# A change to a kernel

A Trainium2 kernel in raw Bass. Each change is traced through the code before it is run; then its result is given, and at the end why.

## The inputs

From the reference program:

~~~python
kernel_name = 'mk_prb_d2_jaxref_r4_91a37f'
~~~

The reference program's inputs, by name, type and shape:

~~~text
L0_attn_x: float32 [1, 4096, 256]
L0_attn_Wq: float32 [1024, 256]
L0_attn_Wk: float32 [1024, 256]
L0_attn_Wv: float32 [1024, 256]
L0_attn_Wo: float32 [256, 1024]
L0_attn_Wg: float32 [16, 256]
L0_attn_Wb: float32 [16, 256]
L0_attn_cq_w: float32 [1024, 1, 4]
L0_attn_cq_b: float32 [1024]
L0_attn_ck_w: float32 [1024, 1, 4]
L0_attn_ck_b: float32 [1024]
L0_attn_cv_w: float32 [1024, 1, 4]
L0_attn_cv_b: float32 [1024]
L0_ffn_router_w: float32 [16, 256]
L0_ffn_router_bias: float32 [16]
L0_ffn_up_proj: float32 [16, 256, 128]
L0_ffn_gate_proj: float32 [16, 256, 128]
L0_ffn_down_proj: float32 [16, 128, 256]
L0_ffn_sh_gate: float32 [256, 256]
L0_ffn_sh_up: float32 [256, 256]
L0_ffn_sh_down: float32 [256, 256]
L1_attn_Wq: float32 [256, 256]
L1_attn_bq: float32 [256]
L1_attn_Wk: float32 [256, 256]
L1_attn_bk: float32 [256]
L1_attn_Wv: float32 [256, 256]
L1_attn_bv: float32 [256]
L1_attn_Wo: float32 [256, 256]
L1_attn_bo: float32 [256]
L1_ffn_router_prob: float32 [4, 512, 4]
L1_ffn_norm_w: float32 [256]
L1_ffn_norm_b: float32 [256]
L1_ffn_q_w: float32 [256, 256]
L1_ffn_q_b: float32 [256]
L1_ffn_k_w: float32 [256, 256]
L1_ffn_k_b: float32 [256]
L1_ffn_v_w: float32 [256, 256]
L1_ffn_v_b: float32 [256]
L1_ffn_o_w: float32 [256, 256]
L1_ffn_o_b: float32 [256]
~~~

## The kernel

This version passes the check below. Parts that the changes do not touch are left out, as marked.

~~~python
from contextlib import ExitStack
import numpy as np
import concourse.bass as bass
from concourse import mybir
F32 = mybir.dt.float32
F16 = mybir.dt.float16
U32 = mybir.dt.uint32
ALU = mybir.AluOpType
ACT = mybir.ActivationFunctionType
AX = mybir.AxisListType
P = 128
T = 4096
D = 256
KC = D // P
NT = T // P
BLK = 512
NB = T // BLK
H0, KD = 16, 64
NPAIR = H0 * KD // P
C = 64
# ... lines 21 to 24 left out
NE, HID = 16, 128
# ... lines 26 to 30 left out
HF = 8
DF = D // HF
EX = 4
EPS = 1e-5
QK_SCALE = 32.0
SCORE_SCALE = D ** -0.5 / QK_SCALE ** 2
CONST_COLS = {}
def shape_constants():
    p = np.arange(P)
    half, s = p // C, p % C
# ... lines 41 to 72 left out
    at = 0
# ... lines 74 to 81 left out
def spread(ap, shape):
    return ap.to_broadcast(shape)
def looped(nc, eng, count):
    return nc.Fori(0, count, engines=[eng.engine], hint_back_edge=True)
def wait_apart(eng, g, *waits):
    values = [eng.to_reg(value) for _, value in waits]
    eng.wait_ge(g.const_in, 16)
    for (sem, _), value in zip(waits, values):
        eng.wait_ge(sem, value)
def wait_each(eng, *waits):
    for sem, value in waits:
        eng.wait_ge(sem, value)
def phase_norm_router(nc, g, ctx):
    def sb(name, shape, dt=F32):
        return ctx.enter_context(nc.sbuf_tensor(name, shape, dt))
    def ps(name, shape):
        return ctx.enter_context(nc.psum_tensor(name, shape, F32))
    sems = []
    def sem(name):
        sems.append(ctx.enter_context(nc.semaphore(name)))
        return sems[-1]
# ... lines 103 to 111 left out
    GATES = 2 * NPAIR
# ... lines 113 to 123 left out
    both = sb("both", [P, NT, NE])
# ... lines 125 to 154 left out
    xt_d, stage_d, kept_d, lin_d, z_d = (sem(s) for s in ("xt_d", "stage_d", "kept_d", "lin_d", "z_d"))
# ... lines 156 to 158 left out
        sem(s) for s in ("tile_sum_d", "tile_sum_s", "sum_before_d", "n_tok_d", "n_tok_s", "above_d", "n_tile_d", "n_tile_b_d"))
    last_tile_d, last_tile_s, done_by_d, owner_d, owner_s, slot_mm, picked_d, slot_d, slot_s = (
        sem(s) for s in ("last_tile_d", "last_tile_s", "done_by_d", "owner_d", "owner_s", "slot_mm", "picked_d", "slot_d", "slot_s"))
# ... lines 162 to 192 left out
    def _(dve):
# ... lines 194 to 202 left out
        def normalise(i, odd, uses):
            dve.wait_ge(rstd_d, i + 1)
            if not isinstance(uses, int) or uses > 0:
                dve.wait_ge(rows_out[odd], uses * 16)
            for r in range(G):
                v.tensor_scalar(xn[:, odd, r, :], x_all[:, bass.ds(i * G + r, 1), :].rearrange("p a d -> p (a d)"),
                                mean_var[:, r, 0:1], rstd[:, r:r + 1], ALU.subtract, ALU.mult).then_inc(xn_d, 1)
# ... lines 210 to 302 left out
        po = nc.gpsimd
# ... lines 304 to 319 left out
    def _(act):
        a = nc.scalar
        def stage(i, odd):
# ... lines 323 to 331 left out
            for q in range(P // C):
                for h in range(2):
                    at = NE + h * GATES
# ... lines 335 to 356 left out
        te = nc.tensor
# ... lines 358 to 405 left out
def phase_projections(nc, g, ctx):
    def sb(name, shape, dt=F32):
        return ctx.enter_context(nc.sbuf_tensor(name, shape, dt))
    sems = []
    def sem(name):
        sems.append(ctx.enter_context(nc.semaphore(name)))
        return sems[-1]
# ... lines 413 to 415 left out
    RING = 4
# ... lines 417 to 434 left out
    conv_in, scaled, cleared, zero_d, tiny_d, slots_out = sem("conv_in"), sem("scaled"), sem("cleared"), sem("zero"), sem("tiny"), sem("slots_out")
# ... lines 436 to 470 left out
        te = nc.tensor
# ... lines 472 to 562 left out
        po = nc.gpsimd
# ... lines 564 to 566 left out
def phase_delta(nc, g, ctx):
    def sb(name, shape, dt=F32):
        return ctx.enter_context(nc.sbuf_tensor(name, shape, dt))
    def ps(name, banks=1):
        return ctx.enter_context(nc.psum_tensor(name, [P, NPAIR, banks * C], F32))
    sems = []
    def sem(name):
        sems.append(ctx.enter_context(nc.semaphore("d_" + name)))
        return sems[-1]
# ... lines 576 to 594 left out
    both = [sb(f"both{x}", [P, NPAIR, 2 * C]) for x in range(2)]
# ... lines 596 to 609 left out
    p_o, p_u, p_kq = ps("pd_o"), ps("pd_u"), ps("pd_kq", 2)
# ... lines 611 to 615 left out
    wo_in, cleared = sem("wo_in"), sem("cleared")
    old_d, res_d, ress_d, w_d, u_d, o_d, ocp_d = (sem(s) for s in ("old", "res", "ress", "w", "u", "o", "ocp"))
# ... lines 618 to 622 left out
    first_d, turn_d, step_d, last_d, upmm_d, up_d = (sem2(s) for s in ("first", "turn", "step", "last", "upmm", "up"))
# ... lines 624 to 656 left out
        for it in range(-2, LAST + 1):
# ... lines 658 to 660 left out
    def _(sp):
        def load_sums(dst, n, swapped, done):
            for x in range(2):
                for h in range(2):
                    half = 1 - h if swapped else h
# ... lines 666 to 704 left out
    def _(pe):
        te = nc.tensor
        def product(p, h, out, to, lhs, rhs, start=True, stop=True, shared=False):
# ... lines 708 to 730 left out
        def keys(n, x):
# ... lines 732 to 1139 left out
        po = nc.gpsimd
# ... lines 1141 to 1221 left out
def phase_experts(nc, g, ctx):
    def sb(name, shape, dt=F32):
        return ctx.enter_context(nc.sbuf_tensor(name, shape, dt))
    sems = []
    def sem(name):
        sems.append(ctx.enter_context(nc.semaphore("e_" + name)))
        return sems[-1]
    RING = 8
    LEAD = RING - 2
    SUB = BLK // P
# ... lines 1232 to 1241 left out
    banks = [ctx.enter_context(nc.psum_tensor(f"e_bank{n}", [P, BLK], F32)) for n in range(8)]
# ... lines 1243 to 1249 left out
        sem(n) for n in ("xt", "xtc", "gu", "tanh", "silu", "glu", "ht", "htc", "dn", "y"))
# ... lines 1251 to 1280 left out
        te = nc.tensor
# ... lines 1282 to 1370 left out
    def _(dve):
# ... lines 1372 to 1392 left out
        def one(x, gu, h, dn):
            if gu is not None:
                act_n = act_h[:, gu % 2, :]
                dve.wait_ge(tanh_d, gu + 1)
                v.scalar_tensor_tensor(act_n, act_n, 1.0, p_gu[gu % 2][:, 0:HID], ALU.add, ALU.mult).then_inc(silu_d, 1)
# ... lines 1398 to 1400 left out
                v.tensor_tensor(hidden[:, gu % 2, :], act_n, p_gu[gu % 2][:, HID:2 * HID], ALU.mult).then_inc(glu_d, 1)
# ... lines 1402 to 1407 left out
def phase_second_norm(nc, g, ctx):
    def sb(name, shape, dt=F32):
        return ctx.enter_context(nc.sbuf_tensor(name, shape, dt))
    def ps(name):
        return ctx.enter_context(nc.psum_tensor(name, [P, 512], F32))
    sems = []
    def sem(name):
        sems.append(ctx.enter_context(nc.semaphore("s_" + name)))
        return sems[-1]
# ... lines 1417 to 1425 left out
    base = sb("base", [P, 2, D])
# ... lines 1427 to 1449 left out
    zeros = sb("zeros", [P, BLK], F16)
# ... lines 1451 to 1453 left out
    cleared = sem("cleared")
    x_d = [sem(f"x_in{r}") for r in range(2)]
    routed_in = [sem(f"routed_in{r}") for r in range(2)]
    half_d, routed_d, x1_d, st1_d, mv1_d, ve1_d, rs1_d, xn1_d, st2_d, mv2_d, ve2_d, rs2_d, z_d = (
        sem(n) for n in ("half", "routed", "x1", "st1", "mv1", "ve1", "rs1", "xn1", "st2", "mv2", "ve2", "rs2", "z"))
    xnt_d, xns_d, zt_d, zs_d, kv_d, q_d, qk_d, v_d = (sem(n) for n in ("xnt", "xns", "zt", "zs", "kv", "q", "qk", "v"))
    kpre_d, vone_d, kmin_d, kexp_d, kf_d, sum_d, acc_d, qmin_d, qmax_d, qexp_d, qf_d = (
        sem(n) for n in ("kpre", "vone", "kmin", "kexp", "kf", "sum", "acc", "qmin", "qmax", "qexp", "qf"))
    f_d, hi_d, rest_d, lo_d, vout_d, base_d = (sem(n) for n in ("f", "hi", "rest", "lo", "vout", "base"))
# ... lines 1463 to 1466 left out
    TILES = NT // EX
# ... lines 1468 to 1473 left out
    def steps(engine, one):
        def fixed(s):
            return Tile(s, s % 2, s // 2) if 0 <= s < NT else None
        for s in range(4):
            one(fixed(s + 1), fixed(s), fixed(s - 1), fixed(s - 2), fixed(s - 3))
        with looped(nc, engine, NT // 2 - 3) as i:
# ... lines 1480 to 1482 left out
        for s in range(NT - 2, NT + 3):
            one(fixed(s + 1), fixed(s), fixed(s - 1), fixed(s - 2), fixed(s - 3))
    block = ctx.enter_context(nc.Block())
    @block.sync
    def _(sp):
        rows = "(c p) n -> p c n"
        for dst, src in ((kv_w[:], g.given["lin_kv_t"].rearrange(rows, p=P)), (q_w[:], g.given["lin_q_t"].rearrange(rows, p=P)),
                         (qk_w[:], g.given["nest_qk_t"].rearrange(rows, p=P)), (v_w[:], g.given["nest_v_t"].rearrange(rows, p=P)),
                         (kv_b[:], g.given["lin_kv_b"].partition_broadcast(P)), (v_b[:], g.given["nest_v_b"].partition_broadcast(P)),
                         (q_b[:], g.given["lin_q_b"][:, :]), (qk_b[:], g.given["nest_qk_b"][:, :]), (norm_wb[:], g.given["norm_wb"][:, :, :])):
            sp.dma_start(dst, src).then_inc(w_in, 16)
        sp.wait_ge(cleared, 3)
        for n in (0, 1, NQK, NQK + 1):
            sp.dma_start(g.parts_d[n, :, T:], zeros[:]).then_inc(pad_out, 16)
        def load(n):
            sp.wait_ge(half_d, n.free)
            sp.dma_start(x_in[:, n.r, :], g.given["x"][bass.ds(n.t * P, P), :]).then_inc(x_d[n.r], 16)
        def one(ahead, a, b, c, d):
            if ahead is not None:
                load(ahead)
            if b is not None:
                wait_apart(sp, g, (base_d, b.t + 1))
                sp.dma_start(g.base_d[bass.ds(b.t * P, P), :], base[:, b.r, :]).then_inc(base_out[b.r], 16)
            if d is not None:
                wait_apart(sp, g, (qf_d, d.t + 1))
                sp.dma_start(g.lin_q_d[:, :, bass.ds(d.t * P, P)].rearrange("c p t -> p c t"), q_feat[:, d.r]).then_inc(q_out[d.r], 16)
                wait_apart(sp, g, (lo_d, d.t + 1))
                sp.dma_start(g.parts_d[:, :, bass.ds(d.t * P, P)].rearrange("n p t -> p n t"),
# ... lines 1511 to 1514 left out
        for r in range(2):
            sp.wait_ge(base_out[r], 16 * NT // 2)
            sp.wait_ge(q_out[r], 16 * NT // 2)
            sp.wait_ge(parts_out[r], 16 * NT // 2)
    @block.gpsimd
    def _(pool):
# ... lines 1521 to 1527 stand in the diff
                pool.wait_ge(x1_d, t - 1)
            for k in range(TOPK):
                po.indirect_dma_start(share[:, r, k, :], None, g.y_d[:, :], bass.IndirectOffsetOnAxis(ap=g.slot[:, t, k:k + 1], axis=0)
                                      ).then_inc(routed_in[r], 16)
        fetch(0)
        def root(a, n, mv_d, ve_d, rs_d, used_d):
            r = a.r
            wait_apart(pool, g, (used_d, a.free), (mv_d, a.t + 1))
            po.tensor_scalar(var_eps[:, r, n:n + 1], mean_var[:, r, n, 1:2], EPS, None, ALU.add).then_inc(ve_d, 1)
            pool.wait_ge(ve_d, a.t + 1)
            po.tensor_tensor(rstd[:, r, n:n + 1], var_eps[:, r, n:n + 1], g.minus_half[:], ALU.pow).then_inc(rs_d, 1)
        def add_base(a):
            pool.wait_ge(base_out[a.r], a.uses * 16)
            pool.wait_ge(xn1_d, a.t + 1)
            po.tensor_tensor(base[:, a.r, :], x1[:, a.r, :], xn1[:, a.r, :], ALU.add).then_inc(base_d, 1)
        def query_features(c):
# ... lines 1544 to 1546 left out
            po.tensor_tensor(q_feat[:, c.r], q_max[:, c.r], q_min[:, c.r], ALU.add).then_inc(qf_d, 1)
# ... lines 1548 to 1551 left out
        for s in range(NT + 3):
            a, c, d = (Tile(t, t % 2, t // 2) if 0 <= t < NT else None for t in (s, s - 2, s - 3))
            if s + 1 < NT:
# ... lines 1555 to 1565 left out
    def _(pe):
        te = nc.tensor
# ... lines 1568 to 1607 left out
        def sums(d):
# ... lines 1609 to 1613 left out
            last.then_inc(sum_d, 1)
# ... lines 1615 to 1626 left out
    def _(act):
        a_ = nc.scalar
        act.wait_ge(ready, READY)
        def key_exp(n):
            act.wait_ge(kmin_d, n.t + 1)
            a_.activation(k_min[:, n.r, :], k_min[:, n.r, :], ACT.Exp).then_inc(kexp_d, 1)
        def query_exp(n):
            act.wait_ge(qmin_d, n.t * KC + KC)
            a_.activation(q_min[:, n.r], q_min[:, n.r], ACT.Exp).then_inc(qexp_d, 1)
        def keep_turned(b):
# ... lines 1637 to 1639 left out
            a_.activation(xn1_t[:, r], p_xn[:, 0:D].rearrange("p (c t) -> p c t", c=KC), ACT.Copy).then_inc(xns_d, 1)
            wait_apart(act, g, (qk_d, b.free), (zt_d, t + 1))
            for c in range(KC):
                last = a_.activation(z_t[:, r, c, :], p_z[:, c * P:(c + 1) * P], ACT.Identity,
                                     bias=norm_t[:, 1, c, bass.ds(t, 1)], scale=norm_t[:, 0, c, bass.ds(t, 1)])
            last.then_inc(zs_d, 1)
        def high(n):
# ... lines 1647 to 1654 left out
            a_.activation(qk_parts[:, r, 0], qk_f[:, r], ACT.Copy).then_inc(hi_d, 1)
        def low(d):
            act.wait_ge(rest_d, d.t + 1)
            a_.activation(qk_parts[:, d.r, 1], qk_rest[:, d.r], ACT.Copy).then_inc(lo_d, 1)
# ... lines 1659 to 1671 left out
    def _(dve):
        v = nc.vector
        dve.wait_ge(w_in, 16 * LOADS)
        dve.wait_ge(cleared, 3)
        keep = g.c("keep").rearrange("p (c e) -> p c e", c=KC)
        for n in range(2):
            for c in range(KC):
                for e in range(EX):
                    v.tensor_scalar(norm_t[:, n, c, e * TILES:(e + 1) * TILES], spread(keep[:, c, e:e + 1], [P, TILES]),
                                    norm_wb[:, c, n:n + 1], None, ALU.mult).then_inc(ready, 1)
        v.tensor_scalar(qk_b[:], qk_b[:], QK_SCALE, None, ALU.mult).then_inc(ready, 1)
        v.memset(g.kv_sum[:], 0.0).then_inc(acc_d, 1)
        def residual(a):
# ... lines 1685 to 1687 left out
            v.tensor_tensor(x1[:, r, :], x_in[:, r, :], g.attn_tok[:, bass.ds(t, 1), :].rearrange("p a d -> p (a d)"), ALU.add).then_inc(half_d, 1)
            dve.wait_ge(routed_in[r], a.uses * 32 + 32)
            for k, (done, ready) in enumerate(((half_d, routed_d), (routed_d, x1_d))):
                dve.wait_ge(done, t + 1)
                v.scalar_tensor_tensor(x1[:, r, :], share[:, r, k, :], g.weight[:, bass.ds(t, 1), k], x1[:, r, :], ALU.mult, ALU.add).then_inc(ready, 1)
# ... lines 1693 to 1696 left out
        def normed(a):
# ... lines 1698 to 1700 left out
            v.tensor_scalar(xn1[:, r, :], x1[:, r, :], mean_var[:, r, 0, 0:1], rstd[:, r, 0:1], ALU.subtract, ALU.mult).then_inc(xn1_d, 1)
# ... lines 1702 to 1705 left out
        def nested(a):
# ... lines 1707 to 1709 left out
            v.tensor_scalar(z[:, r, :], xn1[:, r, :], mean_var[:, r, 1, 0:1], rstd[:, r, 1:2], ALU.subtract, ALU.mult).then_inc(z_d, 1)
        def keys_values(n):
            t, r = n.t, n.r
            dve.wait_ge(sum_d, n.free)
            dve.wait_ge(kf_d, n.free)
            dve.wait_ge(kv_d, t + 1)
            v.tensor_tensor(k_pre[:, r, :], p_kv[:, 0:D], kv_b[:, 0:D], ALU.add).then_inc(kpre_d, 1)
            v.tensor_tensor(v_ones[:, r, :, 0:P], p_kv[:, D:].rearrange("p (c t) -> p c t", c=KC),
                            kv_b[:, D:].rearrange("p (c t) -> p c t", c=KC), ALU.add).then_inc(vone_d, 1)
            dve.wait_ge(kpre_d, t + 1)
            v.tensor_scalar(k_min[:, r, :], k_pre[:, r, :], 0.0, None, ALU.min).then_inc(kmin_d, 1)
        def queries(n):
# ... lines 1722 to 1724 left out
            for c in range(KC):
                v.tensor_scalar(q_min[:, r, c, :], p_q[:, c * P:(c + 1) * P], q_b[:, c:c + 1], 0.0, ALU.add, ALU.min).then_inc(qmin_d, 1)
                v.tensor_scalar(q_max[:, r, c, :], p_q[:, c * P:(c + 1) * P], q_b[:, c:c + 1], 0.0, ALU.add, ALU.max).then_inc(qmax_d, 1)
            dve.wait_ge(kexp_d, t + 1)
            v.scalar_tensor_tensor(k_feat[:, r, :], k_pre[:, r, :], 0.0, k_min[:, r, :], ALU.max, ALU.add).then_inc(kf_d, 1)
# ... lines 1730 to 1736 stand in the diff
            t = d.t
            dve.wait_ge(acc_d, t + 1)
            dve.wait_ge(sum_d, t + 1)
            v.tensor_tensor(g.kv_sum[:].rearrange("p c n -> p (c n)"), g.kv_sum[:].rearrange("p c n -> p (c n)"),
                            p_sum[:, 0:KC * (P + 1)], ALU.add).then_inc(acc_d, 1)
        def one(ahead, a, b, c, d):
# ... lines 1743 to 1750 left out
            if c is not None:
                queries(c)
            if a is not None:
                nested(a)
            if c is not None:
                values(c)
        steps(dve, one)
def phase_attention(nc, g, ctx):
    def sb(name, shape, dt=F32):
        return ctx.enter_context(nc.sbuf_tensor(name, shape, dt))
    sems = []
    def sem(name):
        sems.append(ctx.enter_context(nc.semaphore("a_" + name)))
        return sems[-1]
    HP = HF // 2
    NKT = T // P
    KB = T // BLK
    SUB = BLK // P
    ROW = 3 * DF
# ... lines 1770 to 1777 stand in the diff
    ROW_AT = (ROW, ROW - DF)
# ... lines 1779 to 1821 stand in the diff
    READY = 3 * NB + sum(D >> (b * EX // NB) < D for b in range(NB)) + 2 * KC
    g.used_sems = sems
    def place(h):
        return h // (HF // KC), (h % (HF // KC)) * DF
    def blocks(engine, one):
# ... lines 1827 to 1832 stand in the diff
    def max_step(k):
        hh, rest = divmod(k, NMAX // 2)
        return (hh,) + divmod(rest, KB)
    block = ctx.enter_context(nc.Block())
    @block.sync
    def _(sp):
        def load_queries(b, p):
            for hh in range(2):
                c, at = place(2 * p + hh)
                for n, part in enumerate((0, 0, 1)):
                    sp.dma_start(queries[n * DF:(n + 1) * DF, p, hh, :],
                                 g.parts_d[part * 2 * KC + c, at:at + DF, bass.ds(b * BLK, BLK)]).then_inc(q_in[p], 16)
        for p in range(HP):
            load_queries(0, p)
            for h in (2 * p, 2 * p + 1):
                c, at = place(h)
                for n, part in enumerate((0, 1, 0)):
                    sp.dma_start(keys[n * DF:(n + 1) * DF, h, :], g.parts_d[part * 2 * KC + KC + c, at:at + DF, 0:T]).then_inc(keys_in[p], 16)
# ... lines 1851 to 1857 stand in the diff
            sp.dma_start(g.out[bass.ds(b * BLK, BLK), :].rearrange("(s p) d -> p s d", p=P), out[:]).then_inc(out_out, 16)
        def one(b, before):
# ... lines 1860 to 1866 stand in the diff
                        store(before)
                    sp.wait_ge(out_d, b * SUB)
                    sp.dma_start(base[:], g.base_d[bass.ds(b * BLK, BLK), :].rearrange("(s p) d -> p s d", p=P)).then_inc(base_in, 16)
        blocks(sp, one)
        store(NB - 1)
        sp.wait_ge(out_out, 16 * NB)
    @block.gpsimd
    def _(pool):
        po = nc.gpsimd
        po.tensor_copy(eye_h[:], g.c("eye")).then_inc(cleared, 1)
        po.memset(nest_ob[:], 0.0).then_inc(cleared, 1)
        pool.wait_ge(cleared, 2)
        po.memset(keys[ROW:KR, :, :], MAX_ROW).then_inc(cleared, 1)
        pool.wait_ge(w_in, 64)
        pool.wait_ge(cleared, 3)
        keep = g.c("keep").rearrange("p (c e) -> p c e", c=KC)
        for b in range(NB):
            e = b * EX // NB
            m = D >> e
            for c in range(KC):
                po.tensor_scalar(nest_ob[:, c, b, 0:m], nest_o[:, c, 0:m], keep[:, c, e:e + 1], None, ALU.mult).then_inc(ready, 1)
            po.tensor_tensor(bias_b[:, b, 0:m], bias[:, 0:m], nest_b[:, 0:m], ALU.add).then_inc(ready, 1)
            if m < D:
                po.tensor_copy(bias_b[:, b, m:], bias[:, m:]).then_inc(ready, 1)
        for c in range(KC):
            po.tensor_tensor(kv_block[:, c, :], g.kv_sum[:, c, 0:P], g.c("head_block"), ALU.mult).then_inc(ready, 1)
            po.tensor_scalar(ks_block[:, c, :], g.c("head_block"), g.kv_sum[:, c, P:], None, ALU.mult).then_inc(ready, 1)
        pool.wait_ge(ready, READY)
        def normalise(n, p):
# ... lines 1896 to 1916 stand in the diff
    def _(pe):
        te = nc.tensor
        def max_product(n, p, k):
            hh, sub, kb = max_step(k)
            if k >= 2 or not isinstance(n, int) or n > 0:
                pe.wait_ge(red_d, n * NMAX + (k - 1))
            for x in range(2):
                at = sub * P + x * HALF
                last = te.matmul(p_m[k % 2][x * HALF:(x + 1) * HALF, :], queries[0:ROW, p, hh, at:at + HALF],
                                 keys[0:ROW, 2 * p + hh, kb * BLK:(kb + 1) * BLK], start=True, stop=True)
            last.then_inc(mm_d, 1)
        def max_rows(n):
            wait_apart(pe, g, (neg_d, n + 1))
            for hh in range(2):
                for sub in range(SUB):
# ... lines 1932 to 1953 stand in the diff
            last.then_inc(fin_d, 1)
        pe.wait_ge(q_in[0], 16 * LOADS)
        pe.wait_ge(keys_in[0], 16 * LOADS)
        for k in range(NMAX):
            max_product(0, 0, k)
        pe.wait_ge(cleared, 3)
        max_rows(0)
        pe.wait_ge(q_in[1], 16 * LOADS)
        pe.wait_ge(keys_in[1], 16 * LOADS)
        for k in range(EARLY):
            max_product(1, 1, k)
# ... lines 1965 to 1993 stand in the diff
                        c = DENS_AT.index(j)
                        if c == 0:
                            pe.wait_ge(ready, READY)
                            pe.wait_ge(lq_in, b * 16 + 16)
                            pe.wait_ge(out_d, b * SUB)
                        else:
                            pe.wait_ge(dene_d, b * KC + c)
                        te.matmul(p_f[:], ks_block[:, c, :], lin_q[:, c, :], start=True, stop=True).then_inc(dens_d, 1)
                    if p == 3 and j in NUMS_AT:
                        c = NUMS_AT.index(j)
                        pe.wait_ge(dene_d, b * KC + KC)
                        pe.wait_ge(lin_d, b * KC + c)
                        te.matmul(p_f[:], kv_block[:, c, :], lin_q[:, c, :], start=True, stop=True).then_inc(nums_d, 1)
                    if j == NKT - 2:
                        if p == 0 and before is not None:
                            pe.wait_ge(out_d, b * SUB)
                        if p == 1:
                            pe.wait_ge(dene_d, b * KC + KC)
                        if p == 3:
# ... lines 2013 to 2020 stand in the diff
    def _(act):
        a = nc.scalar
        def copy_rows(n, p):
            act.wait_ge(row_d, n + 1)
# ... lines 2025 to 2050 stand in the diff
        def max_reduce(n, k):
            hh, sub, kb = max_step(k)
            dve.wait_ge(mm_d, n * NMAX + (k + 1))
            v.tensor_reduce(part_max[:, hh * SUB + sub, kb:kb + 1], p_m[k % 2][:], AX.X, ALU.max).then_inc(red_d, 1)
        def max_end(n):
            dve.wait_ge(row_d, n)
            dve.wait_ge(red_d, n * NMAX + NMAX)
            v.tensor_reduce(row_max[:], part_max[:], AX.X, ALU.max).then_inc(max_d, 1)
            dve.wait_ge(max_d, n + 1)
# ... lines 2060 to 2070 stand in the diff
                dve.wait_ge(out_out, b * 16)
            dve.wait_ge(fin_d, b * SUB + (s + 1))
            v.tensor_tensor(out[:, s, :], p_f[:, 0:D], base[:, s, :], ALU.add).then_inc(out_d, 1)
        for k in range(NMAX):
            max_reduce(0, k)
        max_end(0)
        for k in range(EARLY):
            max_reduce(1, k)
# ... lines 2079 to 2099 stand in the diff
                        c = DENS_AT.index(j - 1)
                        if c == 0:
                            dve.wait_ge(lin_d, b * KC)
                        dve.wait_ge(dens_d, b * KC + (c + 1))
                        v.tensor_scalar(den[:, c, :], p_f[:], 1e-6, None, ALU.add).then_inc(dene_d, 1)
                    if p in (1, 2) and j >= DENR_AT and j % 2 == 1:
                        c, i = p - 1, (j - DENR_AT) // 2
                        dve.wait_ge(dene_d, b * KC + (c + 1))
                        piece = den[:, c, i * PW:(i + 1) * PW]
                        v.reciprocal(piece, piece).then_inc(denr_d, 1)
                    if p == 3 and j - 1 in NUMS_AT:
                        c = NUMS_AT.index(j - 1)
                        if c == 0:
# ... lines 2113 to 2122 stand in the diff
            add_base(NB - 1, s)
def clear_semaphores(nc, g):
    runs = []
    for num in sorted(sem.num for sem in g.used_sems):
        if runs and num == runs[-1][1]:
            runs[-1][1] = num + 1
        else:
            runs.append([num, num + 1])
    for start, end in runs:
        nc.gpsimd.sem_clear(range(start, end))
def build(nc, shapes):
    g = Shared()
    g.given = {name: nc.dram_tensor(name, shape, F32, kind="ExternalInput").ap() for name, shape in shapes.items()}
    g.const_d = g.given["constants"]
# ... lines 2137 to 2142 left out
    g.parts_d = nc.dram_tensor("parts_d", (2 * 2 * KC, P, T + BLK), F16, kind="Internal").ap()
    g.lin_q_d = nc.dram_tensor("lin_q_d", (KC, P, T), F32, kind="Internal").ap()
    g.base_d = nc.dram_tensor("base_d", (T, D), F32, kind="Internal").ap()
    with ExitStack() as whole:
        def sb(name, shape, dt=F32):
            return whole.enter_context(nc.sbuf_tensor(name, shape, dt))
        until_norm = whole.enter_context(ExitStack())
        g.xn_t = until_norm.enter_context(nc.sbuf_tensor("xn_t_all", [P, KC, T], F32, side="right"))
# ... lines 2151 to 2155 left out
        g.slot = sb("slot", [P, NT, TOPK], U32)
        g.weight = sb("weight", [P, NT, TOPK])
        g.owner = sb("owner", [P, SLOT_TILES], U32)
        g.proj_in = whole.enter_context(nc.semaphore("proj_in"))
        g.experts_in = whole.enter_context(nc.semaphore("experts_in"))
        g.const_in = whole.enter_context(nc.semaphore("const_in"))
        rows = "(c p) n -> p c n"
        with ExitStack() as until_sum:
            def sb3(name, shape):
                return until_sum.enter_context(nc.sbuf_tensor(name, shape, F32))
# ... lines 2166 to 2168 left out
            g.expert_loads = [(g.sh_gate_sb[:], g.given["sh_gate_t"].rearrange(rows, p=P)), (g.sh_up_sb[:], g.given["sh_up_t"].rearrange(rows, p=P)),
                              (g.sh_down_sb[:], g.given["sh_down_t"].rearrange(rows, p=P))]
            with nc.sbuf_tensor("proj_w_sb", [P, 3, KC, H0 * KD], F32) as g.proj_w_sb:
                g.proj_loads = [(g.proj_w_sb[:, n], g.given[w].rearrange(rows, p=P)) for n, w in enumerate(("wk_t", "wq_t", "wv_t"))]
# ... lines 2173 to 2177 left out
                clear_semaphores(nc, g)
            g.attn_tok = until_norm.enter_context(nc.sbuf_tensor("attn_tok", [P, NT, D], F32, side="right"))
            with ExitStack() as ctx:
                phase_delta(nc, g, ctx)
            clear_semaphores(nc, g)
# ... lines 2183 to 2189 stand in the diff
        until_norm.close()
        with ExitStack() as ctx:
            phase_attention(nc, g, ctx)
INPUTS = {}
def lay_out(inputs):
# ... lines 2195 to 2213 left out
    out["lin_o_b"] = a["L1_attn_bo"]
# ... lines 2215 to 2220 left out
    out["nest_o_b"] = a["L1_ffn_o_b"]
# ... lines 2222 to 2230 left out
~~~

## The check

Each version is built for the chip and then run in the instruction-level simulator with its race detector on. The run must end, and the outputs must be finite and agree with the reference within bounds. A version can fail by a data race, a semaphore race, a deadlock, NaN or inf, wrong values, a read of memory that it has not written, or a refusal by the build. The simulator fills memory that was never written with NaN and refuses most reads of bytes that still belong to an earlier tile.

## Change 1, to the kernel above

~~~diff
--- before.py
+++ after.py
@@ -1521,7 +1521,7 @@
         po = nc.gpsimd
         po.memset(zeros[:], 0.0).then_inc(cleared, 1)
         po.memset(v_ones[:], 1.0).then_inc(cleared, 1)
-        po.memset(g.v_one[:], 1.0).then_inc(cleared, 1)
+        po.memset(g.one_v[:], 1.0).then_inc(cleared, 1)
         def fetch(t):
             r = t % 2
             if t >= 2:
@@ -1730,7 +1730,7 @@
         def values(n):
             t = n.t
             dve.wait_ge(v_d, t + 1)
-            v.tensor_tensor(g.v_one[:, bass.ds(t, 1), :, 0:3:2, :].rearrange("p a n h d -> p (a n) h d"),
+            v.tensor_tensor(g.v_one[:, bass.ds(t, 1)].rearrange("p a n h d -> p (a n) h d"),
                             p_v[:, 0:D].rearrange("p (n h d) -> p n h d", h=2, d=DF), v_b[:].rearrange("p (n h d) -> p n h d", h=2, d=DF),
                             ALU.add).then_inc(vout_d, 1)
         def sums(d):
@@ -1770,8 +1770,6 @@
     KR = ROW + 1
     VW = 2 * DF
     HALF = P // 2
-    NUM = (slice(0, DF), slice(3 * DF, P))
-    DEN = (slice(DF, 2 * DF), slice(2 * DF, 3 * DF))
     NMAX = 2 * SUB * KB
     MAX_END = NKT - 3
     EARLY = NMAX - 2 * MAX_END
@@ -1779,43 +1777,52 @@
     PIECES = 8
     PW = BLK // PIECES
     MAX_ROW = 2.0 ** 15
-    FINAL_AT = (20, 22, 24, 26)
+    FINAL_AT = (22, 24, 26, 28)
+    RING = 4
+    UNITS = 2 * NKT
+    PAIRS = NKT // 2
+    QUADS = NKT // 4
+    BLOCK_UNITS = HP * UNITS
+    TAKE_AT, DEN_AT, INVERT_AT, NORMALISE_AFTER = 2, 3, 6, 9
     DENS_AT, DENR_AT = (1, 4), 2 * PIECES + 1
     NUMS_AT = (3, 7)
     keys = sb("keys", [P, HF, T], F16)
     queries = sb("queries", [P, HP, 2, BLK], F16)
     eye_h = sb("eye_h", [P, P], F16)
-    prob = sb("prob", [P, 2, 2, BLK])
+    prob = sb("prob", [P, RING, 2, BLK])
+    pair_sum = sb("pair_sum", [P, 2, 2, 2, BLK])
     part_max = sb("part_max", [P, 2 * SUB, KB])
     row_max = sb("row_max", [P, 2 * SUB])
     neg_max = sb("neg_max", [P, 2 * SUB], F16)
-    o_raw = sb("o_raw", [P, BLK])
-    o_inv = sb("o_inv", [P, BLK])
-    o_num = sb("o_num", [P, BLK])
+    o_odd = sb("o_odd", [HALF, BLK])
+    d_odd = sb("d_odd", [HALF, BLK])
+    d_all = sb("d_all", [HALF, BLK])
+    o_inv = sb("o_inv", [HALF, BLK])
+    o_num = sb("o_num", [HALF, BLK])
     attn = sb("attn", [P, KC, BLK])
     lin_q = sb("lin_q", [P, KC, BLK])
     kv_block = sb("kv_block", [P, KC, P])
     ks_block = sb("ks_block", [P, KC, P])
     den = sb("den", [P, KC, BLK])
-    lin = sb("lin", [P, KC, BLK])
     lin_o = sb("lin_o", [P, KC, D])
     nest_o = sb("nest_o", [P, KC, D])
     nest_ob = sb("nest_ob", [P, KC, NB, D])
-    bias = sb("bias", [P, D])
-    nest_b = sb("nest_b", [P, D])
     bias_b = sb("bias_b", [P, NB, D])
     base = sb("base_block", [P, SUB, D])
     out = sb("out_tile", [P, SUB, D])
-    p_s = [ctx.enter_context(nc.psum_tensor(f"p_s{n}", [P, 2, BLK], F32)) for n in range(2)]
+    bias, nest_b = out[:, 0, :], out[:, 1, :]
+    p_s = [ctx.enter_context(nc.psum_tensor(f"p_s{n}", [P, BLK], F32)) for n in range(3)]
     p_m = [ctx.enter_context(nc.psum_tensor(f"p_m{n}", [P, BLK], F32)) for n in range(2)]
     p_o = ctx.enter_context(nc.psum_tensor("p_o", [P, BLK], F32))
+    p_d = ctx.enter_context(nc.psum_tensor("p_d", [P, BLK], F32))
     p_f = ctx.enter_context(nc.psum_tensor("p_f", [P, BLK], F32))
     w_in, cleared, ready = sem("w_in"), sem("cleared"), sem("ready")
     keys_in = [sem(f"keys_in{n}") for n in range(HP)]
     q_in = [sem(f"q_in{n}") for n in range(HP)]
     s_d, exp_d, pv_d, mm_d, red_d, max_d, neg_d, row_d, rowc_d = (
         sem(n) for n in ("s", "exp", "pv", "mm", "red", "max", "neg", "row", "rowc"))
-    o_d, num_d, inv_d, attn_d = sem("o"), sem("num"), sem("inv"), sem("attn")
+    o_d, inv_d, attn_d = sem("o"), sem("inv"), sem("attn")
+    sum_d, den_d, odd_d, dodd_d, dall_d = (sem(n) for n in ("sum", "den", "odd", "dodd", "dall"))
     lq_in, base_in, dens_d, dene_d, denr_d, nums_d, lin_d, fin_d, bb_d, out_d, out_out = (
         sem(n) for n in ("lq_in", "base_in", "dens", "dene", "denr", "nums", "lin", "fin", "bb", "out", "out_out"))
     LOADS = 6
@@ -1827,6 +1834,16 @@
         one(0, None)
         with looped(nc, engine, NB - 1) as i:
             one(i + 1, i)
+    def bank_of(p, u):
+        at = p * UNITS + u
+        return 1 if at == BLOCK_UNITS - 1 else at % 3
+    def since(p, u):
+        at = p * UNITS + u
+        return {0: 4, 1: 2, 2: 4, BLOCK_UNITS - 1: 2}.get(at, 3)
+    def rows_of(side, hh):
+        return slice((2 * side + hh) * DF, (2 * side + hh + 1) * DF)
+    def before_pair(b, before, p):
+        return b * HP + (p - 1) if p > 0 else before * HP + (HP - 1) if before is not None else None
     def max_steps(j):
         start = EARLY + 2 * j if j < MAX_END else 2 * (j - MAX_END)
         return range(start, start + 2)
@@ -1851,7 +1868,7 @@
             if p == 0:
                 for dst, src in ((lin_o[:], g.given["lin_o_t"].rearrange("(c p) n -> p c n", p=P)),
                                  (nest_o[:], g.given["nest_o_t"].rearrange("(c p) n -> p c n", p=P)),
-                                 (bias[:], g.given["lin_o_b"].partition_broadcast(P)), (nest_b[:], g.given["nest_o_b"].partition_broadcast(P))):
+                                 (bias, g.given["lin_o_b"].partition_broadcast(P)), (nest_b, g.given["nest_o_b"].partition_broadcast(P))):
                     sp.dma_start(dst, src).then_inc(w_in, 16)
         def store(b):
             sp.wait_ge(out_d, b * SUB + SUB)
@@ -1860,7 +1877,7 @@
             sp.wait_ge(nums_d, b * KC)
             sp.dma_start(lin_q[:], g.lin_q_d[:, :, bass.ds(b * BLK, BLK)].rearrange("c p t -> p c t")).then_inc(lq_in, 16)
             for p in range(HP):
-                sp.wait_ge(s_d, (b * HP + p + 1) * NKT)
+                sp.wait_ge(s_d, (b * HP + p + 1) * UNITS)
                 load_queries(b + 1, p)
                 if p == 0:
                     if before is not None:
@@ -1896,21 +1913,29 @@
             for hh in range(2):
                 c, at = place(2 * p + hh)
                 pool.wait_ge(attn_d, n * 2 + hh)
-                pool.wait_ge(num_d, n * 2 + hh + 1)
+                pool.wait_ge(o_d, n + 1)
                 pool.wait_ge(inv_d, (n + 1) * PIECES)
-                po.tensor_tensor(attn[at:at + DF, c, :], o_num[DEN[hh], :], o_inv[DEN[hh], :], ALU.mult).then_inc(attn_d, 1)
+                po.tensor_tensor(attn[at:at + DF, c, :], o_num[rows_of(0, hh), :], o_inv[rows_of(0, hh), :], ALU.mult).then_inc(attn_d, 1)
+        def add_pair(n, w, first):
+            pool.wait_ge(exp_d, n * UNITS + 4 * w + 4)
+            if not first or w >= 4:
+                pool.wait_ge(den_d, n * QUADS + (w // 2 - 1))
+            at = 2 * w % RING
+            po.tensor_tensor(pair_sum[:, w // 2 % 2, w % 2], prob[:, at], prob[:, at + 1], ALU.add).then_inc(sum_d, 1)
         def one(b, before):
             for p in range(HP):
-                if p == 0:
-                    if before is not None:
-                        normalise(before * HP + (HP - 1), HP - 1)
-                    pool.wait_ge(attn_d, b * HF)
-                    pool.wait_ge(base_in, b * 16 + 16)
-                    po.tensor_tensor(base[:], base[:], spread(bias_b[:, bass.ds(b, 1), :], [P, SUB, D]), ALU.add).then_inc(bb_d, 1)
-                    pool.wait_ge(bb_d, b + 1)
-                    pool.wait_ge(fin_d, b * SUB)
-                else:
-                    normalise(b * HP + (p - 1), p - 1)
+                n = b * HP + p
+                done = before_pair(b, before, p)
+                for w in range(PAIRS):
+                    add_pair(n, w, done is None)
+                    if w == NORMALISE_AFTER:
+                        if p == 1:
+                            pool.wait_ge(fin_d, b * SUB)
+                        if done is not None:
+                            normalise(done, (p - 1) % HP)
+                        if p == 2:
+                            pool.wait_ge(base_in, b * 16 + 16)
+                            po.tensor_tensor(base[:], base[:], spread(bias_b[:, bass.ds(b, 1), :], [P, SUB, D]), ALU.add).then_inc(bb_d, 1)
         blocks(pool, one)
         normalise(NB * HP - 1, HP - 1)
     @block.tensor
@@ -1932,22 +1957,29 @@
                     last = te.matmul(p_f[ROW_AT[hh]:ROW_AT[hh] + 1, sub * P:(sub + 1) * P], neg_max[:, hh * SUB + sub:hh * SUB + sub + 1], eye_h[:],
                                      start=True, stop=True)
             last.then_inc(row_d, 1)
-        def values(n, p, j, hh):
-            if hh == 0:
-                if j == 0:
-                    pe.wait_ge(o_d, n)
-                pe.wait_ge(exp_d, n * NKT + (j + 1))
-            product = te.matmul(p_o[64 * hh:64 * hh + VW, :], g.v_one[:, j, p, hh:hh + 2, :].rearrange("p a d -> p (a d)"), prob[:, j % 2, hh, :],
-                                start=j == 0, stop=j == NKT - 1)
-            if hh == 1:
-                product.then_inc(pv_d, 1)
+        def values(n, p, w):
+            if w == 0:
+                pe.wait_ge(o_d, n)
+            for side in range(2):
+                for hh in range(2):
+                    j = 2 * w + side
+                    product = te.matmul(p_o[rows_of(side, hh), :], g.v_one[:, j, p, hh, :], prob[:, j % RING, hh, :], start=w == 0, stop=w == PAIRS - 1)
+            product.then_inc(pv_d, 1)
+        def denominators(n, q):
+            if q == 0:
+                pe.wait_ge(dall_d, n)
+            pe.wait_ge(sum_d, n * PAIRS + 2 * q + 2)
+            for side in range(2):
+                for hh in range(2):
+                    product = te.matmul(p_d[rows_of(side, hh), :], g.one_v[:], pair_sum[:, q % 2, side, hh, :], start=q == 0, stop=q == QUADS - 1)
+            product.then_inc(den_d, 1)
         def final(b, s):
             if s == 0:
                 pe.wait_ge(lin_d, b * KC + KC)
                 pe.wait_ge(attn_d, b * HF + HF)
             pe.wait_ge(out_d, b * SUB + s)
             for c in range(KC):
-                te.matmul(p_f[:, 0:D], lin[:, c, s * P:(s + 1) * P], lin_o[:, c, :], start=c == 0, stop=False)
+                te.matmul(p_f[:, 0:D], den[:, c, s * P:(s + 1) * P], lin_o[:, c, :], start=c == 0, stop=False)
             for c in range(KC):
                 last = te.matmul(p_f[:, 0:D], attn[:, c, s * P:(s + 1) * P], nest_ob[:, c, bass.ds(b, 1), :].rearrange("p a d -> p (a d)"),
                                  start=False, stop=c == KC - 1)
@@ -1965,29 +1997,36 @@
         def one(b, before):
             for p in range(HP):
                 n = b * HP + p
+                done = before_pair(b, before, p)
                 nxt = (p + 1) % HP
                 nxt2 = (p + 2) % HP
                 pe.wait_ge(rowc_d, n * 2 + 2)
                 for j in range(NKT):
-                    pe.wait_ge(exp_d, n * NKT + (j - 1) if before is not None or p > 0 or j > 0 else 0)
+                    if before is not None or p > 0 or j > 0:
+                        pe.wait_ge(exp_d, n * UNITS + max(2 * j + hh - since(p, 2 * j + hh) + 1 for hh in range(2)))
                     for hh in range(2):
+                        u = 2 * j + hh
                         for x in range(2):
                             at = j * P + x * HALF
-                            last = te.matmul(p_s[j % 2][x * HALF:(x + 1) * HALF, hh, :], keys[0:KR, 2 * p + hh, at:at + HALF], queries[0:KR, p, hh, :],
+                            last = te.matmul(p_s[bank_of(p, u)][x * HALF:(x + 1) * HALF, :], keys[0:KR, 2 * p + hh, at:at + HALF], queries[0:KR, p, hh, :],
                                              start=True, stop=True)
-                    last.then_inc(s_d, 1)
+                        last.then_inc(s_d, 1)
                     if j == MAX_END:
                         pe.wait_ge(keys_in[nxt2], 16 * LOADS)
                         pe.wait_ge(q_in[nxt2], (b + 1) * (16 * LOADS) if p < HP - 2 else (b + 2) * (16 * LOADS))
-                    for k in max_steps(j):
+                    for half, k in enumerate(max_steps(j)):
                         max_product(n + 1 if j < MAX_END else n + 2, nxt if j < MAX_END else nxt2, k)
-                    for hh in range(2):
-                        if j > 0:
-                            values(n, p, j - 1, hh)
-                        elif p > 0:
-                            values(b * HP + (p - 1), p - 1, NKT - 1, hh)
-                        elif before is not None:
-                            values(before * HP + (HP - 1), HP - 1, NKT - 1, hh)
+                        if half == 0:
+                            if j % 4 == 3:
+                                values(n, p, j // 2 - 1)
+                            elif j % 4 == 1 and j > 1:
+                                values(n, p, j // 2 - 1)
+                            elif j == 1 and done is not None:
+                                values(done, (p - 1) % HP, PAIRS - 1)
+                            elif j % 4 == 2 and j > 2:
+                                denominators(n, j // 4 - 1)
+                            elif j == 2 and done is not None:
+                                denominators(done, QUADS - 1)
                     if p == 0 and before is not None and j in FINAL_AT:
                         final(before, FINAL_AT.index(j))
                     if p == 1 and j in DENS_AT:
@@ -2013,8 +2052,9 @@
                             pe.wait_ge(lin_d, b * KC + KC)
                         max_rows(n + 1)
         blocks(pe, one)
-        for hh in range(2):
-            values(NB * HP - 1, HP - 1, NKT - 1, hh)
+        pe.wait_ge(exp_d, NB * HP * UNITS)
+        values(NB * HP - 1, HP - 1, PAIRS - 1)
+        denominators(NB * HP - 1, QUADS - 1)
         for s in range(SUB):
             final(NB - 1, s)
     @block.scalar
@@ -2025,26 +2065,35 @@
             for hh in range(2):
                 a.activation(queries[ROW:KR, p, hh, :], p_f[ROW_AT[hh]:ROW_AT[hh] + 1, :], ACT.Copy).then_inc(rowc_d, 1)
         copy_rows(0, 0)
-        def take_nums(n):
-            act.wait_ge(attn_d, n * 2)
-            act.wait_ge(o_d, n + 1)
-            for hh in range(2):
-                a.activation(o_num[DEN[hh], :], o_raw[NUM[hh], :], ACT.Copy).then_inc(num_d, 1)
+        def take_odd(n):
+            act.wait_ge(o_d, n)
+            act.wait_ge(pv_d, n * PAIRS + PAIRS)
+            a.activation(o_odd[:], p_o[HALF:P, :], ACT.Copy).then_inc(odd_d, 1)
+        def take_odd_dens(n):
+            act.wait_ge(dall_d, n)
+            act.wait_ge(den_d, n * QUADS + QUADS)
+            a.activation(d_odd[:], p_d[HALF:P, :], ACT.Copy).then_inc(dodd_d, 1)
         def one(b, before):
             for p in range(HP):
                 n = b * HP + p
+                done = before_pair(b, before, p)
                 for j in range(NKT):
-                    act.wait_ge(pv_d, n * NKT + (j - 1) if before is not None or p > 0 or j > 0 else 0)
-                    act.wait_ge(s_d, n * NKT + (j + 1))
-                    a.activation(prob[:, j % 2], p_s[j % 2][:], ACT.Exp, scale=SCORE_SCALE).then_inc(exp_d, 1)
-                    if j == 1 and p > 0:
-                        take_nums(b * HP + (p - 1))
-                    elif j == 1 and before is not None:
-                        take_nums(before * HP + (HP - 1))
+                    if j % 2 == 0 and (done is not None or j >= RING):
+                        act.wait_ge(pv_d, n * PAIRS + (j // 2 - 1))
+                        act.wait_ge(sum_d, n * PAIRS + (j // 2 - 1))
+                    for hh in range(2):
+                        u = 2 * j + hh
+                        act.wait_ge(s_d, n * UNITS + (u + 1))
+                        a.activation(prob[:, j % RING, hh], p_s[bank_of(p, u)][:], ACT.Exp, scale=SCORE_SCALE).then_inc(exp_d, 1)
+                    if done is not None and j == TAKE_AT:
+                        take_odd(done)
+                    if done is not None and j == DEN_AT:
+                        take_odd_dens(done)
                     if j == NKT - 2:
                         copy_rows(n + 1, (p + 1) % HP)
         blocks(act, one)
-        take_nums(NB * HP - 1)
+        take_odd(NB * HP - 1)
+        take_odd_dens(NB * HP - 1)
     @block.vector
     def _(dve):
         v = nc.vector
@@ -2060,11 +2109,14 @@
             v.tensor_scalar(neg_max[:], row_max[:], -1.0 / MAX_ROW, None, ALU.mult).then_inc(neg_d, 1)
         def take(n):
             dve.wait_ge(attn_d, n * 2)
-            dve.wait_ge(pv_d, n * NKT + NKT)
-            v.tensor_copy(o_raw[:], p_o[:]).then_inc(o_d, 1)
+            dve.wait_ge(odd_d, n + 1)
+            v.tensor_tensor(o_num[:], p_o[0:HALF, :], o_odd[:], ALU.add).then_inc(o_d, 1)
+        def take_dens(n):
+            dve.wait_ge(dodd_d, n + 1)
+            v.tensor_tensor(d_all[:], p_d[0:HALF, :], d_odd[:], ALU.add).then_inc(dall_d, 1)
         def invert(n, i):
-            dve.wait_ge(o_d, n + 1)
-            v.reciprocal(o_inv[:, i * PW:(i + 1) * PW], o_raw[:, i * PW:(i + 1) * PW]).then_inc(inv_d, 1)
+            dve.wait_ge(dall_d, n + 1)
+            v.reciprocal(o_inv[:, i * PW:(i + 1) * PW], d_all[:, i * PW:(i + 1) * PW]).then_inc(inv_d, 1)
         def add_base(b, s):
             if s == 0:
                 dve.wait_ge(bb_d, b + 1)
@@ -2079,21 +2131,18 @@
         def one(b, before):
             for p in range(HP):
                 n = b * HP + p
-                if p > 0:
-                    done = b * HP + (p - 1)
-                elif before is not None:
-                    done = before * HP + (HP - 1)
-                else:
-                    done = None
+                done = before_pair(b, before, p)
                 for j in range(NKT):
                     if j == MAX_END:
                         max_end(n + 1)
                     for k in max_steps(j):
                         max_reduce(n + 1 if j < MAX_END else n + 2, k)
-                    if done is not None and j == 0:
+                    if done is not None and j == TAKE_AT:
                         take(done)
-                    if done is not None and j % 2 == 1 and j < 2 * PIECES:
-                        invert(done, j // 2)
+                    if done is not None and j == DEN_AT:
+                        take_dens(done)
+                    if done is not None and j % 2 == 0 and INVERT_AT <= j < INVERT_AT + 2 * PIECES:
+                        invert(done, (j - INVERT_AT) // 2)
                     if p == 0 and before is not None and j - 1 in FINAL_AT:
                         add_base(before, FINAL_AT.index(j - 1))
                     if p == 1 and j - 1 in DENS_AT:
@@ -2113,10 +2162,11 @@
                             dve.wait_ge(fin_d, b * SUB)
                             dve.wait_ge(denr_d, (b + 1) * (KC * PIECES))
                         dve.wait_ge(nums_d, b * KC + (c + 1))
-                        v.tensor_tensor(lin[:, c, :], p_f[:], den[:, c, :], ALU.mult).then_inc(lin_d, 1)
+                        v.tensor_tensor(den[:, c, :], p_f[:], den[:, c, :], ALU.mult).then_inc(lin_d, 1)
         blocks(dve, one)
         last = NB * HP - 1
         take(last)
+        take_dens(last)
         for i in range(PIECES):
             invert(last, i)
         for s in range(SUB):
@@ -2183,7 +2233,8 @@
             with ExitStack() as ctx:
                 phase_experts(nc, g, ctx)
             clear_semaphores(nc, g)
-        g.v_one = sb("v_one", [P, NT, HF // 2, 3, DF])
+        g.v_one = sb("v_one", [P, NT, HF // 2, 2, DF])
+        g.one_v = sb("one_v", [P, DF])
         g.kv_sum = sb("kv_sum", [P, KC, P + 1])
         with ExitStack() as ctx:
             phase_second_norm(nc, g, ctx)
~~~

### Trace

1. Hunks in order.
- Second norm: Pool sets `g.one_v` to 1.0 in place of `g.v_one`; DVE `values` writes the whole `g.v_one[:, t]`.
- Constants and tiles: `prob` ring of 4, new `pair_sum`, `o_odd`, `d_odd`, `d_all`; `lin` dropped; `bias`, `nest_b` alias `out`; `p_s` is three single banks; new `p_d`; semaphores `sum_d, den_d, odd_d, dodd_d, dall_d`.
- Helpers `bank_of`, `since`, `rows_of`, `before_pair`.
- SP: bias loads into `out`; `s_d` counted in `UNITS`.
- Pool: `normalise` rows, new `add_pair`, base add moved to p == 2.
- PE: `values` per pair w, `denominators`, `final` reads `den`, scores per unit.
- ACT: Exp per unit, `take_odd`, `take_odd_dens`.
- DVE: `take`, `take_dens`, `invert`; the linear product written over `den`.
- Build: `v_one` has 2 slices, `one_v` is new.

2. Numbers. NKT = 32, HP = 4, UNITS = 64, PAIRS = 16, QUADS = 8, BLOCK_UNITS = 256, DF = 32, NMAX = 64, MAX_END = 29, EARLY = 6. PSUM: 3 + 2 + `p_o` + `p_d` + `p_f` = 8 banks, the full count.

3. SBUF change per partition, attention phase. `prob` 8 to 16 KiB (+8); `pair_sum` +16; five 2 KiB `o_`/`d_` tiles against three (+4); `lin` −4; `bias`, `nest_b` −2; `v_one` 48 to 32 KiB (−16); `one_v` +128 B. Net +6,272 B. Printed tiles: keys 65,536, queries 8,192, eye 256, prob 16,384, pair_sum 16,384, maxima about 304, o/d tiles 10,240, attn, lin_q, den 12,288, kv/ks blocks 2,048, lin_o and nest_o 4,096, nest_ob 16,384, bias_b 8,192, base and out 8,192, v_one 32,768, one_v 128, kv_sum 1,032, slot and weight 512. Sum 202,936 B, against about 212,992 usable. Some sizes, such as those of the constants and `owner`, are left out, so the total cannot be closed; about 10 KiB remain for all that is left out.

4. Score banks. `at` = 252, 253, 254 use banks 0, 1, 2; 255 uses 1; next block 0, 1, 2 use 0, 1, 2. Previous user of each: 255←253 (2), 0←252 (4), 1←255 (2), 2←254 (4), others 3 back. This equals `since`. The PE wait at p = 0, j = 0 is max(−3, 0) = `exp_d >= n*64`; at j = 1, max(−1, 1) = n*64+1; generally max(2j−2, 2j−1) = 2j−1; at p = 3, j = 31, max(60, 62) = 62. Each covers the Exp of the bank's previous user. ACT reads the bank after `s_d >= n*UNITS + u + 1`.

5. Does `values`, which lost its `exp_d` wait, read `prob` too early? At j = 3 it handles w = 0, tiles 0 and 1, units 0 to 3, needing `exp_d >= n*64+4`; the j = 3 wait was n*64+5. At j = 5, w = 1 needs 8 and has 9. At j = 31, w = 14 needs 60 and has 61 or 62. `values(done, 15)` at j = 1 needs n*64 and has n*64+1. The tail has `pe.wait_ge(exp_d, NB * HP * UNITS)`. Odd j from 3 to 31 give w = 0..14, plus 15 later: 16 increments of `pv_d` per n.

6. Reuse of `prob`. ACT at even j overwrites tiles j−4 and j−3, pair j/2−2, needing n*16 + j/2 − 1 of both `pv_d` and `sum_d`; both waits are printed. At j = 0 it is n*16−1, w = 14 of the previous n, issued at PE j = 31. At j = 2 it is n*16, issued at PE j = 1, which needs only Exp unit 0 of n. At j = 4 it needs w = 0 from PE j = 3, which needs unit 4, tile 2, already issued. No cycle forms here.

7. `pair_sum`. `add_pair(w)` writes slot `w//2 % 2`, last read by quad w//2 − 2, so `den_d >= n*8 + w//2 − 1`, as printed; for n = 0, w < 4 the slots are fresh. `denominators(n, q)` runs at j = 4q+6 (q = 0..6 at j = 6..30) and q = 7 at next j = 2, waiting `sum_d >= n*16+2q+2`. Cycle test: PE j = 6 needs pairs 0, 1, which need `den_d >= n*8−1` and units up to 8. ACT j = 4 needs `sum_d >= n*16+1`; pair 0 needs quad 6 of n−1, done at j = 30. Pair 2 needs `den_d >= n*8`, from PE j = 2; ACT needs it at j = 8. Pair 4 needs PE j = 6; ACT needs it at j = 12. All point backwards.

8. `p_o` and `p_d`. `rows_of` gives partitions 0, 32, 64, 96: four groups, one quadrant each. The Trainium skill page "PSUM — Partial Sum Buffer" states that groups in different quadrants of one bank are independent, so each `start` clears only its own bits. All four use the full 128 rows, so they are column tiles, not row tiles; the Trainium skill page "TensorE: Matmul & The Clock Gate" allows column positions 0/32/64/96. ACT reads `p_o[64:128]` after `pv_d >= n*16+16`; DVE reads `p_o[0:64]` after `odd_d >= n+1`, hence after both. PE restarts at j = 3 after `o_d >= n`. `p_d` follows the same chain through `den_d`, `dodd_d`, `dall_d`. Timing: ACT `take_odd_dens` at j = 3 needs PE j = 2, which needs pair 15 of n−1; DVE `take` at its j = 2 follows `red` of steps EARLY + 2j and EARLY + 2j + 1, and PE's j = 3 first `max_product` needs only DVE j = 2's first reduce. PE `values` at j = 3 then waits for `take`, which needs ACT past j = 2. That resolves.

9. Operands. `take` has one PSUM input and one SBUF input, both from partition 0. `normalise` reads `o_num` and `o_inv` at the same start partition. Values: side 0 sums even tiles, side 1 odd tiles; denominators side 0 and 1 hold pairs 2q and 2q+1; the halves add to the full sums per head, replicated over 32 rows by `one_v`, set before PE reads it in an earlier phase. `v_one[:, t]` as (a n) h d is [4, 2, 32], matching `p_v`.

10. Buffer reuse on DVE. `take(n)` waits `attn_d >= 2n`, so `normalise(n−1)` has read `o_num` and `o_inv`; later `invert(n)` issues behind that wait. Does `take_dens(n)` overwrite `d_all` under `invert(n−1)`? `attn_d >= 2n` implies `inv_d >= n*8` through `normalise`. ACT's `o_odd` and `d_odd` are guarded by `o_d >= n`, `dall_d >= n`.

11. Pool stall. `normalise(done)` after w = 9 waits `inv_d`; the last piece is at DVE j = 20, needing PE's max products at j = 20, needing `exp_d >= 39`, ACT j = 19, whose wait at j = 18 needs pair 7. Pair 9 needs ACT j = 19. Pair 10 is first needed at ACT j = 24 and PE j = 26. `final` at j = 22 needs `attn_d >= b*8+8` from this normalise, free by then.

12. `attn`, `base`, `den`. `normalise` of pair 0 occurs at p == 1 after `fin_d >= b*SUB`. The base add at p == 2 waits `base_in`; the dropped `bb_d` and `attn_d` waits guarded nothing it shares; DVE waits `bb_d >= b+1`. `den` is rewritten at p == 1 after `dens_d`, whose c = 0 matmul waits `out_d >= b*SUB`, after the finals read it. The product waits `denr_d`; `final` waits `lin_d`. `max_rows` at p = 0, j = 30 waits `out_d`, last `add_base` at DVE j = 29.

13. `out` alias. Pool reads `bias`, `nest_b` after `w_in >= 64`, then waits `ready >= READY` before any `add_pair`; the first DVE write to `out` follows `bb_d >= 1`, which Pool raises later.

14. Forecast. No race, cycle or wrong count was found; the open risk is SBUF space and the builder's handling of the partition-96 outputs. The riskiest new access is `values` reading `prob` with no wait of its own, closed by the `exp_d` wait ahead of the same j's score matmuls. The version is expected to pass.

Verdict before the run: it passes the check (chance of passing: 66 in 100).

### Result

The version failed with a data race.

~~~text
RaceCondition: Serialization hazard (Pool instruction with Q7 core 0 reading SBUF partitions 32-47 then Pool instruction with Q7 core 2 reading SBUF partitions 32-47): the earlier instruction is Pool instruction #1001 and engine Pool is only synchronized with Pool instructions through #1000 when the current instruction issues; two Q7 cores both reading, or both writing, the same 16 SBUF partitions at the same time can corrupt data and hang the Pool engine (seen on trn2 hardware). Make the Pool engine wait for the earlier instruction's completion before it issues the current one.
Earlier instruction:
I-35290 :  PL TensorTensor wait:S[a_inv]>=8 out=[dt.float32@attn_set+32768:[[1024, 32], [1, 512]]] in=[dt.float32@o_num_set+16384:[[512, 32], [1, 512]], dt.float32@o_inv_set+16384:[[512, 32], [1, 512]]] op=AluOpType.mult  update:S[a_attn]++1
Current instruction:
I-35293 :  PL TensorTensor wait:S[a_den]>=12 out=[dt.float32@pair_sum_set+2048:[[4096, 128], [1, 1024]]] in=[dt.float32@prob_set:[[4096, 128], [1, 1024]], dt.float32@prob_set+1024:[[4096, 128], [1, 1024]]] op=AluOpType.add  update:S[a_sum]++1
~~~

## Trying a fix

The message sets Pool #1001, the `normalise` multiply with hh = 1 and n = 0 (`a_inv` >= 8), against the later `add_pair` with n = 1, w = 10, whose wait is 1*8 + 4 = 12 on `a_den`. Cores count from an operand's start: core 0 reads `o_num` at partitions 32-47, core 2 reads `prob` there. The change put `add_pair` behind `normalise`; only #1000 is waited for, through `attn_d` >= 1. The repair must await #1001, so `normalise` ends with `attn_d` >= n*2+2, which also covers the base add at p == 2. The reverse side slips too: for pairs 1 and 3, hh = 0 writes `attn` at partition 64 with core 0 while w = 9 may still write `pair_sum` there with core 4. A `sum_d` wait before `normalise` mends it. The tail is ordered through `inv_d`.

~~~diff
--- before.py
+++ after.py
@@ -1917,4 +1917,5 @@
                 pool.wait_ge(inv_d, (n + 1) * PIECES)
                 po.tensor_tensor(attn[at:at + DF, c, :], o_num[rows_of(0, hh), :], o_inv[rows_of(0, hh), :], ALU.mult).then_inc(attn_d, 1)
+            pool.wait_ge(attn_d, n * 2 + 2)
         def add_pair(n, w, first):
             pool.wait_ge(exp_d, n * UNITS + 4 * w + 4)
@@ -1933,4 +1934,5 @@
                             pool.wait_ge(fin_d, b * SUB)
                         if done is not None:
+                            pool.wait_ge(sum_d, n * PAIRS + (w + 1))
                             normalise(done, (p - 1) % HP)
                         if p == 2:
~~~

Each narrow multiply is now fenced from the 128-partition Pool work on both sides, and the existing `attn_d` wait separates hh = 0 from hh = 1. Both new waits count increments that Pool has already issued: 10 pairs of the current n, and two multiplies per finished n. They add no cycle and no space. The remaining risk is a later fault that the early stop hid, such as in the block loop, the finals or the numeric result. Chance of passing: 80 in 100.

The patched version passed the check.

The pass bears out a missing Pool order and shows that the two waits together satisfy the check; it does not show that the `sum_d` wait is needed, and the patched version was not run on a chip. The patch cures the fault with real completion order. It gives up overlap of neighbouring Pool work. Some order is spare: nothing follows the tail's `attn_d` wait, and for pairs 0 and 2 the hh = 0 rows lie on the cores that own them.

## Why change 1 failed

The deciding rule comes from the message: two cores must not both read, or both write, the same 16 partitions at once, even in different tiles. The Trainium skill page "GPSIMD Engine Reference" adds that consecutive Pool instructions are no barrier between cores. Before the change, `pool.wait_ge(attn_d, b * HF)` and `pool.wait_ge(bb_d, b + 1)` fenced the 128-partition base add from `normalise`. The message says that trn2 can corrupt data and hang.

The trace in hindsight. No step compared Pool neighbours by partition. Step 7 tested `add_pair` for slot reuse and cycles, step 11 tested `normalise` for stalls only. Step 12 came closest: "the dropped `bb_d` and `attn_d` waits guarded nothing it shares". It assumed that Pool instructions on different tiles need no order, and that claim is false: those waits kept the 128-partition add apart from the 32-partition `normalise`.

The old code showed the pattern: `pool.wait_ge(attn_d, n * 2 + hh)` stands between two `normalise` products on different rows, and the base add had a wait on Pool's own semaphores before and after it. The new loop puts `add_pair` on both sides of `normalise` with no such wait. Step 14's "No race, cycle or wrong count was found" followed from the gap. The slot counts of step 7 hold, and the SBUF and partition-96 doubts of step 14 fall away, as the patched version keeps those lines and passes.

To carry over. When a change interleaves Pool instructions, compare the start partitions of what they read, and of what they write. Where two starts differ and the operands cover some of the same 16-partition groups through different cores, such as a 32-partition slice starting at 32 beside a 128-partition operand, check that the earlier instruction has completed before the later one issues, through its own semaphore, a chain of waits that implies it or an explicit drain, even where they share no tile. Before dropping a Pool wait on a semaphore that Pool itself raises, ask which neighbour it kept apart.
